# A change to a kernel

A Trainium2 kernel in raw Bass. Each change is traced through the code before it is run; then its result is given, and at the end why.

## The inputs

From the reference program:

~~~python
kernel_name = 'mk_macaron_d1_jaxref_r8_7b21a2'
_drawn_inputs = setup_inputs
def setup_inputs(seed: int=0):
    np.random.seed(seed)
    _w = jnp.asarray
    def _L0_attn_setup():
        import jax, jax.numpy as jnp
        import numpy as np
        HIDDEN = 256
        N_HEADS = 16
        N_KV_HEADS = 4
        HEAD_DIM = 128
        THETA = 10000.0
        MASK_NEG = -2.3819763e+38
        def apply_rotary_emb(x, theta=THETA):
            B, S, H, D = x.shape
            half = D // 2
            freqs = 1.0 / theta ** (jnp.arange(0, D, 2, dtype=jnp.float32) / D)
            ang = jnp.arange(S, dtype=jnp.float32)[:, None] * freqs[None, :]
            cos = jnp.cos(ang)[None, :, None, :]
            sin = jnp.sin(ang)[None, :, None, :]
            xf = x.astype(jnp.float32)
            x1, x2 = (xf[..., :half], xf[..., half:])
            real = x1 * cos - x2 * sin
            imag = x1 * sin + x2 * cos
            return jnp.concatenate([real, imag], axis=-1).astype(x.dtype)
        key = jax.random.key(seed)
        k1, k2, k3 = jax.random.split(key, 3)
        B, S = (2, 256)
        lim_qkv = 1.0 / np.sqrt(HIDDEN)
        lim_o = 1.0 / np.sqrt(N_HEADS * HEAD_DIM)
        x = jax.random.normal(k1, (B, S, HIDDEN), dtype=jnp.float32)
        Wqkv = jax.random.uniform(k2, (HIDDEN, (N_HEADS + 2 * N_KV_HEADS) * HEAD_DIM), minval=-lim_qkv, maxval=lim_qkv, dtype=jnp.float32)
        Wo = jax.random.uniform(k3, (N_HEADS * HEAD_DIM, HIDDEN), minval=-lim_o, maxval=lim_o, dtype=jnp.float32)
        return {'x': x, 'Wqkv': Wqkv, 'Wo': Wo}
    _L0_attn_in = _L0_attn_setup()
    def _L0_ffn_setup():
        import jax, jax.numpy as jnp
        import numpy as np
        B, T, D, F, E, K = (2, 128, 256, 96, 16, 2)
        key = jax.random.key(seed)
        k0, k1, k2, k3, k4 = jax.random.split(key, 5)
        scale = 0.02
        return {'x': jax.random.normal(k0, (B, T, D), dtype=jnp.float32), 'router_w': jax.random.normal(k1, (D, E), dtype=jnp.float32) * scale, 'gate_w': jax.random.normal(k2, (E, D, F), dtype=jnp.float32) * scale, 'up_w': jax.random.normal(k3, (E, D, F), dtype=jnp.float32) * scale, 'down_w': jax.random.normal(k4, (E, F, D), dtype=jnp.float32) * scale}
    _L0_ffn_in = _L0_ffn_setup()
    _d = {'L0_attn_x': _L0_attn_in['x'], 'L0_attn_Wqkv': _L0_attn_in['Wqkv'], 'L0_attn_Wo': _L0_attn_in['Wo'], 'L0_ffn_router_w': _L0_ffn_in['router_w'], 'L0_ffn_gate_w': _L0_ffn_in['gate_w'], 'L0_ffn_up_w': _L0_ffn_in['up_w'], 'L0_ffn_down_w': _L0_ffn_in['down_w']}
    _x0 = _d['L0_attn_x']
    _d['L0_attn_x'] = jax.random.normal(jax.random.fold_in(jax.random.key(seed), 1), (4, 512, 256), dtype=_x0.dtype)
    del _x0
    return _d
def setup_inputs(seed=0):
    import zlib
    import numpy as np
    out = dict(_drawn_inputs(seed))
    spreads = {}
    factors = {'L0_ffn_router_w': 8.0,
     'L0_ffn_gate_w': 7.789,
     'L0_ffn_up_w': 7.719,
     'L0_ffn_down_w': 7.69}
    for name, (base, spread) in spreads.items():
        noise = np.random.default_rng([zlib.crc32(name.encode()), seed]).standard_normal(out[name].shape)
        drawn = base * np.exp(spread * noise) if base else spread * noise
        out[name] = jnp.asarray(drawn.astype(out[name].dtype))
    for name, factor in factors.items():
        out[name] = (out[name] * factor).astype(out[name].dtype)
    return out
~~~

## The kernel

This version passes the check below. Parts that the changes do not touch are left out, as marked.

~~~python
from contextlib import ExitStack
import concourse.bass as bass
import numpy as np
from concourse import mybir
F32 = mybir.dt.float32
F32R = mybir.dt.float32r
BF16 = mybir.dt.bfloat16
I32 = mybir.dt.int32
U32 = mybir.dt.uint32
ALU = mybir.AluOpType
ACT = mybir.ActivationFunctionType
AX_X = mybir.AxisListType.X
# ... lines 13 to 15 left out
class Pool:
    def __init__(self, z, p, n, b0, b1, tiles, halves, at):
        self.p, self.n, self.b0, self.b1, self.tiles, self.halves, self.at = p, n, b0, b1, tiles, halves, at
# ... lines 19 to 24 left out
        self.ns = self.nr + z.E - 1
        self.end, self.left = tiles + self.ns, at + self.nr
class Sizes:
    def __init__(self, x, wqkv, wo, router, gate):
        self.B, self.S, self.D = x
# ... lines 30 to 43 left out
def program(nc, A, z, ctx):
    B, S, D, E, F, T, K, G, KV, N = z.B, z.S, z.D, z.E, z.F, z.T, z.K, z.G, z.KV, z.N
    pools = []
    for n, b0, b1 in ((0, 0, 1), (0, 1, B), (1, 0, B - 1), (1, B - 1, B)):
        before = pools[-1] if pools else None
# ... lines 49 to 52 left out
    TAB, TURNED = max(q.ns for q in pools), 5
    def sb(name, shape, dt, at=ctx):
        return at.enter_context(nc.sbuf_tensor("sb_" + name, shape, dt))
    def sem(name):
        return ctx.enter_context(nc.semaphore(name))
# ... lines 58 to 84 left out
    with ExitStack() as own:
# ... lines 86 to 89 left out
        C.update(placing(own, "C"))
# ... lines 91 to 106 left out
    with ExitStack() as own:
        xT = sb("xT", [P, TURNED, D + 1], F32, own)
# ... lines 109 to 111 left out
        O.update(placing(own, "O"))
# ... lines 113 to 121 left out
    ps = ctx.enter_context(nc.psum_tensor("ps", [P, 8, 512], F32))
    xs = [nc.dram_tensor(f"xs{n}", (pools[n].pairs, RW), F32) for n in range(2)]
    xs += [xs[1], xs[0]]
    ys = [nc.dram_tensor(f"ys{q.p}", (q.ns * P, D), F32) for q in pools]
    RING, XR, FR, GR = 8, 6, 4, 16
# ... lines 127 to 137 left out
    out_done = sem("out_done")
    stat_step = sem("stat_step")
    var_done = sem("var_done")
    power_done = sem("power_done")
    exponent_set = sem("exponent_set")
    xn_done = [sem(f"xn_done{p}") for p in range(4)]
    ln_done = sem("ln_done")
    lt_done = sem("lt_done")
    lx_done = sem("lx_done")
    logit_done = sem("logit_done")
    lcopy_done = sem("lcopy_done")
    gap_done = sem("gap_done")
    gtanh_done = sem("gtanh_done")
    rank_read = sem("rank_read")
    onehot_done = sem("onehot_done")
    rank_done = sem("rank_done")
    to_done = sem("to_done")
    pos_done = sem("pos_done")
    tab_done = sem("tab_done")
    weight_done = sem("weight_done")
    first_in = [sem(f"first_in{r}") for r in range(FR)]
    second_set = sem("second_set")
    scattered = [sem(f"scattered{p}") for p in range(4)]
    xg_in = [sem(f"xg_in{r}") for r in range(XR)]
# ... lines 162 to 167 stand in the diff
    h_done = sem("h_done")
    ht_ps = sem("ht_ps")
    ht_done = sem("ht_done")
    y_ps = sem("y_ps")
    y_evac = sem("y_evac")
    y_out = [sem(f"y_out{r}") for r in range(RING)]
    acc_in = [sem(f"acc_in{t}") for t in range(N)]
    gat_in = [sem(f"gat_in{r}") for r in range(GR)]
    gadd_done = sem("gadd_done")
    a0T_done = sem("a0T_done")
    ax_hi = sem("ax_hi")
    ax_lo = sem("ax_lo")
    axn_done = sem("axn_done")
    proj_done = sem("proj_done")
    proj_act = sem("proj_act")
    proj_dve = sem("proj_dve")
    rope_mul = sem("rope_mul")
    rope_sum = sem("rope_sum")
    q_hi = sem("q_hi")
    q_lo = sem("q_lo")
    s_done = sem("s_done")
    nmax_done = sem("nmax_done")
    exp_done = sem("exp_done")
    recip_done = sem("recip_done")
# ... lines 192 to 195 left out
    a_hi = sem("a_hi")
# ... lines 197 to 199 left out
    UB = KV * T
# ... lines 201 to 203 left out
    def tile_of(b, k):
        return LAST_TILES[k % T] if b == B - 1 and LAST_GROUP <= k < UB else k % T
# ... lines 206 to 208 left out
    def bank_of(m):
        return SBANK + (1 if m == UB * G - 1 else m % 3)
    def bank_before(m):
        M = UB * G
        return next(d for d in range(1, 9) if bank_of((m - d) % M) == bank_of(m % M))
    KCOL, VCOL, VALUES = G, G + 1, G + 2
    LAST_GROUP = UB - T
    LN_GROUP = KV - 2
    ORDER = {
# ... lines 218 to 220 left out
        S,2,3 V,1,0 W,0,0 S,3,0 J,0,3 W,0,1 V,1,1 T,2,0 T,2,1 J,0,5 S,3,1 S,3,2 V,2,0 J,0,6 S,3,3 T,2,2 W,1,0 V,2,1""",
        "act": """
        pt_hi,-1,0 exp,0,0 a_hi,-2,0 exp,0,1 pt_hi,-1,1 pt_hi,-1,2 Ja,0,4 exp,0,2 exp,0,3 pt_hi,-1,3 exp,1,0
        rope_hi,0,4 Ja,0,0 a_hi,-1,0 pt_hi,0,0 exp,1,1 exp,1,2 exp,1,3 rope_hi,0,0 Ja,0,1 pt_hi,1,0 a_hi,0,0 exp,2,0
        exp,2,1 exp,2,2 pt_hi,1,1 Ja,0,2 rope_hi,0,1 exp,2,3 exp,3,0 Ja,0,3 pt_hi,2,0 a_hi,1,0 rope_hi,0,2 Ja,0,5
        pt_hi,2,1 exp,3,1 exp,3,2 Ja,0,6 pt_hi,2,2 exp,3,3 rope_hi,0,3""",
        "dve": """
        pt_lo,-2,2 max,0,0 x_add2,-3,0 recip,-1,0 max,0,1 pt_lo,-1,0 x_add,-3,1 a_lo,-2,0 x_add2,-3,1 Jd,0,4
        pt_lo,-1,1 max,0,2 pt_lo,-1,2 max,0,3 x_add,-2,0 x_add2,-2,0 max,1,0 pt_lo,-1,3 recip,0,0 max,1,1 Jd,0,0
        x_add,-2,1 x_add2,-2,1 max,1,2 a_lo,-1,0 pt_lo,0,0 max,1,3 max,2,0 Jd,0,1 x_add,-1,0 max,2,1 x_add2,-1,0
        max,2,2 recip,1,0 pt_lo,1,0 x_add,-1,1 a_lo,0,0 x_add2,-1,1 Jd,0,2 pt_lo,1,1 x_add,0,0 x_add2,0,0 max,2,3
        max,3,0 Jd,0,3 recip,2,0 x_add,0,1 x_add2,0,1 a_lo,1,0 pt_lo,2,0 max,3,1 max,3,2 pt_lo,2,1 max,3,3 Jd,0,6
        x_add,1,0""",
        "pool": """
        PM,0,4 PL,0,4 PM,0,0 PL,0,0 PM,0,1 PL,0,1 PM,0,2 PM,0,3 PL,0,2 PL,0,3""",
    }
    ORDER_LAST = {
        "pe": """
        S,0,0 T,-1,0 S,0,1 V,-2,2 T,-1,1 T,-1,2 W,-3,1 V,-1,0 S,0,2 W,-2,0 T,-1,3 S,0,3 S,1,0 W,-2,1 S,1,1 V,-1,1
        V,-1,2 T,0,0 V,-1,3 S,1,2 S,1,3 T,0,1 T,0,2 W,-1,0 V,0,0 V,0,1 W,-1,1 S,2,0 V,0,2 S,2,1 T,1,0 S,2,2 T,1,1
        S,2,3 W,0,0 V,1,0 T,1,2 W,0,1 V,1,1 S,3,0 T,1,3 V,1,2 S,3,1 T,2,0 S,3,2 V,1,3 T,2,1 S,3,3 V,2,0 T,3,0 V,2,1
        W,1,0 X,3,0 X,3,1 W,1,1 W,2,0 V,3,0 W,2,1""",
        "act": """
# ... lines 244 to 250 stand in the diff
        pt_lo,0,0 a_lo,-1,0 max,1,1 pt_lo,0,1 max,1,2 x_add,-1,0 x_add2,-1,0 max,1,3 pt_lo,0,2 max,2,0 x_add,-1,1
        x_add2,-1,1 a_lo,0,0 max,2,1 pt_lo,1,0 pt_lo,1,1 max,2,2 max,2,3 x_add,0,0 recip,1,0 x_add2,0,0 pt_lo,1,2
        x_add,0,1 recip,2,0 pt_lo,1,3 max,3,0 x_add2,0,1 max,3,1 max,3,2 pt_lo,2,0 a_lo,1,0 max,3,3 pt_lo,2,1
        x_add,1,0 recip,3,0 a_lo,2,0 x_add2,1,0 pt_lo,3,0 x_add,1,1 x_add2,1,1 x_add,2,0 x_add2,2,0 a_lo,3,0
        x_add,2,1 x_add2,2,1""",
        "pool": "",
    }
    def group_order(engine, g, table=None, first=False):
        out, due = [], carried.get((engine, g - 1), [])
        for item in (table or ORDER)[engine].split():
            what, unit, n = item.split(",")
            k, n = int(unit) + g * T, int(n)
            out.append((what, k, n))
            due = [(wait - 1, w) for wait, w in due]
            if what == "recip":
                out += [("ln", k, step) for step in (LN_FIRST if first else LN_AT).get(k, ())]
            if g == LN_GROUP and what in ("J", "Ja", "Jd") and n == VALUES:
                due = [(after, (what, k, -1 - kk)) for kk, after in enumerate(AX_AFTER[what])]
            out += [w for wait, w in due if wait == 0]
            due = [(wait, w) for wait, w in due if wait > 0]
        carried[engine, g] = due
        return out
    AX_AFTER = {"J": (3, 7), "Ja": (2, 5), "Jd": (2, 6)}
# ... lines 274 to 280 left out
    def task_count(k, col):
        more, k = divmod(k, UB)
# ... lines 283 to 285 left out
        return G + 3 + more * JB[0] + n, G + 1 + more * JB[1] + ropes, G + 2 + more * JB[2] + dv
    def first_counts(r):
        return [r, min(r, G + 1), min(r, G + 1)]
    def counts_of(b, k, col, counts):
        return counts or [JB[i] * b + v for i, v in enumerate(task_count(k, col))]
    def values_use(g):
        if g == 0:
            return G + 2
        n = next(n for n, (k, c) in enumerate(order) if c == VALUES and k // T == g - 1)
        return G + 2 + sum(c != VCOL for _, c in order[:n + 1])
    def wo_bank(b, k, half):
        if half == 0 or b < B - 1 or not LAST_GROUP <= k < UB:
            return WBANK
        return OBANK if k == UB - 1 else JBANK
    AHEAD = 2
# ... lines 301 to 330 left out
        at = (col % 2) * D + k * P
# ... lines 332 to 334 left out
        at = (hq % 2) * D
# ... lines 336 to 338 left out
        at = (EVEN, ODD)[n] + 3
# ... lines 340 to 355 left out
    def block_rows(t):
        half, at = divmod(t % XR, XR // 2)
        home = xf[:].rearrange("p k s -> p (k s)") if half else work[:]
        return home[:, at * RW:(at + 1) * RW]
    KEPT = [(wF_flat, 20 * 512, RW, 0), (wF_flat, EVEN * 512, RW, pools[1].nr - 1), (wA_flat, 24 * 512, D, 0),
            (wF_flat, 32 * 512, D, 0)]
    def kept_block(q, r, width):
        flat, base, pitch, last = KEPT[q.p]
        at = base + pitch * (last - r if last else r)
        return flat[:, at:at + width]
    def block_of_visit(q, s, e):
        flat, base, pitch, last = KEPT[q.p]
        at = e * pitch + (base + (last - s) * pitch) if last else e * -pitch + (base + s * pitch)
# ... lines 369 to 372 left out
        at = 24 * 512 + 8 + q.t0 * RW if q.n == 0 else 36 * 512
# ... lines 374 to 412 left out
        at = 2 * P if q.nt == MT else 2 * P + MT * E
# ... lines 414 to 417 left out
    ONE_YBANK = pools[1].tiles + 21
# ... lines 419 to 431 left out
        at = t * E if q.p == 2 else (2 * h + t) * E
# ... lines 433 to 439 left out
    def x_at(t):
        return ps[:, XBANKS[t % 2], 0:K * P]
# ... lines 442 to 445 left out
    def y_bank(s):
        return YBANKS[s % 2] if s >= pools[2].tiles or s < ONE_YBANK else YBANKS[0]
# ... lines 448 to 457 left out
    def head_of(engine):
        ahead = [item for items in BESIDE.get(engine, {}).values() for item in items]
        return [item for item in group_order(engine, 0) if item[1] >= 0 and item not in ahead]
    def spread(items, extra, start=0.0, end=1.0):
        items = list(items)
        L = len(items)
        at = [int(L * (start + (end - start) * j / max(len(extra), 1))) for j in range(len(extra))]
        for j, (a, e) in enumerate(zip(at, extra)):
# ... lines 466 to 501 left out
    AFTER = {
# ... lines 503 to 505 left out
        "act": {0: {"exp,1,1": 8, "rope_hi,0,0": 9, "exp,2,2": 10, "rope_hi,0,1": 11},
               1: {"exp,0,3": 16, "a_hi,-1,0": 17},
               2: {"a_hi,-2,0": 18}},
# ... lines 509 to 521 left out
    def third_pool(engine, g, items):
        due = [(int(len(items) * (start + (end - start) * j / len(steps))), n)
               for start, end, steps in SHARES[engine].get(g, []) for j, n in enumerate(steps)]
        out, after = [], AFTER[engine].get(g, {})
        for at, (what, k, n) in enumerate(items):
# ... lines 527 to 539 left out
    def steps(n):
        first, second = pools[2 * n:2 * n + 2]
        if n == 0:
            for q in (first, second):
                for i in range(-2, q.ns + 2):
                    yield q, i, q.tiles + i
            return
        for i in range(-2, first.ns + second.ns + 2):
            q, at = (first, i) if i < first.ns else (second, i - first.ns)
            yield q, at, first.tiles + i
    def has_tile(q, at):
        if q.n == 0:
            return q.tiles <= at < q.end
        return pools[2].tiles <= at < pools[3].end
    STARTS = {-2: (0, 1), -1: (2, 3)}, {0: (2, 3), 1: (4, 5)}
    KEEPS = {-2: (0, 1), -1: (2, 3)}, {0: (2, 3), 2: (4, 5)}
    def turned_blocks(q, at):
        i = at - q.tiles if q.n == 0 else at - pools[2].tiles
# ... lines 558 to 562 left out
        elif q.n == 1 and 0 <= at + 4 - pools[3].tiles < pools[3].nr:
            out.append((pools[3], at + 4 - pools[3].tiles))
        return out
    def kept_blocks(q, at):
        i = at - q.tiles if q.n == 0 else at - pools[2].tiles
        out = [(q if q.n == 0 else pools[2], r) for r in KEEPS[q.n].get(i, ())]
        if q.n == 0 and 1 <= i and i + 3 < q.nr:
            out.append((q, i + 3))
        elif q.n == 1 and 3 <= i and i + 3 < pools[2].nr:
            out.append((pools[2], i + 3))
        elif q.n == 1 and 0 <= at + 3 - pools[3].tiles < pools[3].nr:
            out.append((pools[3], at + 3 - pools[3].tiles))
        return out
# ... lines 576 to 578 left out
        at = 36 * 512 + (s % RING) * D
        return wA_flat[:, at:at + D]
    def loaded(t):
        return 16 * (t // XR + 1)
# ... lines 583 to 608 left out
    NORMS = list(enumerate(NORMS))
    chain = {"n": 0, "norms": 0}
    block = ctx.enter_context(nc.Block())
    def gate_up_weights(engine, n):
        width = E * z.GU // GU_PARTS
        for i in range(GU_PARTS):
            engine.dma_start((wF_flat, wA_flat)[n][:, GU_AT[n] + i * width:GU_AT[n] + (i + 1) * width],
                             A["wgu"][:, i * width:(i + 1) * width]).then_inc(w_in[n], 16)
    def down_weights(engine, n):
        width = E * D // DN_PARTS
        for i in range(DN_PARTS):
            engine.dma_start(wF_flat[0:F, DN_AT[n] + i * width:DN_AT[n] + (i + 1) * width],
                             A["wdn"][:, i * width:(i + 1) * width]).then_inc(w_in[n], 16)
    @block.sync
    def _(sp):
        def router_constants(q):
            sp.dma_start(ROUTE[q.p]["cf"][:], A["cf"]).then_inc(cf_in, 16)
        def rank_constants(q):
            sp.dma_start(ROUTE[q.p]["cb"][:], A["cb"]).then_inc(cb_in, 16)
        def table_row(q):
            sp.wait_ge(tab_done, q.p + 1)
            sp.dma_start(row_tab[0:1, q.p % 2 * TAB:q.p % 2 * TAB + q.ns],
                         tab[0:q.ns, q.p:q.p + 1]).then_inc(row_tab_in[q.p], 16)
        def load_block(q, r):
            t = q.at + r
            if r == 0:
# ... lines 635 to 640 stand in the diff
            at = q.tiles + s
            sp.wait_ge(y_evac, at + 1)
            sp.dma_start(ys[q.p][s * P:(s + 1) * P, :], yo(at)).then_inc(y_out[at % RING], 16)
        def mask(n):
            sp.dma_start(mask_slots(n), A["mask"]).then_inc(mask_in[n], 16)
        def first_tiles():
            early, late = pools[0:2]
            for r in range(early.nr):
                load_block(early, r)
            for i in range(2, early.ns + 2):
                if i == 6:
                    table_row(late)
                store_tile(early, i - 2)
                if i == early.ns - RING + 1:
                    for r in range(XR):
                        load_block(late, r)
            for i in range(-2, late.ns + 2):
                if i >= 2:
                    store_tile(late, i - 2)
                for q, r in kept_blocks(late, late.tiles + i):
                    if r + XR < late.nr:
                        load_block(late, r + XR)
                if i == late.nr + E - 4:
                    sp.wait_ge(xt_done, late.tiles + late.nr + E - 5)
                    mask(0)
        def last_tiles(then):
            early, late = pools[2:4]
            blocks = [(early, r) for r in range(early.nr)] + [(late, r) for r in range(late.nr)]
            for r in range(XR):
                load_block(early, r)
            n = XR
            for i in range(late.end - early.tiles + 2):
                if i >= 2:
                    q = pool_of(early.tiles + i - 2)
                    store_tile(q, early.tiles + i - 2 - q.tiles)
                if i == XR:
                    then()
                elif i == early.ns - 12:
                    table_row(late)
                while n < len(blocks) and n < i + 3 + XR and (n < early.nr or i >= early.ns - 10 + n - early.nr):
                    load_block(*blocks[n])
                    n += 1
        for b in range(B):
            sp.dma_start(x[:, b], A["x"][b]).then_inc(x_in[b], 16)
            if b == 0:
                sp.dma_start(ident[:], A["ident"]).then_inc(ident_in, 16)
                router_constants(pools[0])
                rank_constants(pools[0])
        gate_up_weights(sp, 0)
        down_weights(sp, 0)
# ... lines 691 to 693 left out
        for r in range(RING):
            sp.wait_ge(y_out[r], stored(last_in(r, NFIRST)))
        for u in range(LATE, z.UA):
            sp.dma_start(unit(u)[2], A["wattn"][u]).then_inc(raw_in[u], 16)
        sp.wait_ge(proj_done, projected(0))
        router_constants(pools[2])
        sp.wait_ge(proj_done, projected(1))
        rank_constants(pools[2])
        sp.wait_ge(proj_done, projected(KV - 1))
        gate_up_weights(sp, 1)
        sp.wait_ge(pv_done, (B - 1) * PB + tiles_before(LAST_GROUP))
        down_weights(sp, 1)
        sp.wait_ge(wo_done, (G // 2) * ((B - 1) * UB + 2 * T))
        table_row(pools[2])
        sp.wait_ge(q_lo, (G + 1) * KV * B)
        def last_constants():
            sp.wait_ge(pt_done, B * PB)
# ... lines 711 to 713 left out
        for b in range(B - 1):
            sp.wait_ge(gadd_done, 2 * T * (b + 1))
            sp.dma_start(A["out"][b], x[:, b]).then_inc(out_done, 16)
        for t in range(T):
            sp.wait_ge(gadd_done, 2 * T * (B - 1) + 2 * (t + 1))
            sp.dma_start(A["out"][B - 1][:, t], x[:, B - 1, t]).then_inc(out_done, 16)
        sp.wait_ge(out_done, 16 * (B - 1 + T))
    @block.scalar
    def _(act):
        def load_unit(u):
            act.dma_start(unit(u)[2], A["wattn"][u]).then_inc(raw_in[u], 16)
        def weights(u):
            hi, rest, raw = unit(u)
            act.wait_ge(raw_in[u], 16)
            nc.scalar.activation(hi, raw, ACT.Copy).then_inc(w_hi, 1)
        def normalise(q, j):
            mv_q, rs_q = ROUTE[q.p]["mv"][:, 4], ROUTE[q.p]["rs"][:, 1]
            t = q.t0 + j
            if q.p < 2:
                act.wait_ge(ln_done, 1)
                at = t
            elif j < early.shape[2]:
                act.wait_ge(ln_done, 1 + j // T + 1)
                mv_q, rs_q, at = early[:, 0], early[:, 1], j
            else:
                act.wait_ge(ln_done, B)
                at = j - early.shape[2]
            if q.p == 2:
                act.wait_ge(proj_done, projected(0 if j < EARLY_ROWS else 1))
            nc.scalar.activation(row(q, j), x[:, t // T, t % T], ACT.Identity, bias=mv_q[:, at:at + 1],
                                 scale=rs_q[:, at:at + 1]).then_inc(xn_done[q.p], 1)
        def lx_copy(q, h):
            at = q.halves + h
            act.wait_ge(lt_done, at + 1)
            if at >= 2:
                act.wait_ge(logit_done, at if q.p == 2 else at - 1)
            nc.scalar.activation(lx(q, h), ps[:, lx_bank(q, h)], ACT.Copy).then_inc(lx_done, 1)
        def gap_tanh(q):
            act.wait_ge(gap_done, q.p + 1)
            nc.scalar.activation(gap(q, 1), gap(q, 0), ACT.Tanh, scale=-0.5).then_inc(gtanh_done, 1)
        visited = {}
# ... lines 755 to 769 stand in the diff
            block = block_of_visit(q, at, visited[at % 4])
            width = D + 1 if q.n == 0 else D
            nc.scalar.activation(xT[:, s % TURNED, 0:width], block, ACT.Copy).then_inc(xt_done, 1)
        def keep(q, r):
            t = q.at + r
            act.wait_ge(xt_ps, t + 1)
            nc.scalar.activation(kept_block(q, r, D), x_at(t), ACT.Copy).then_inc(xt_kept, 1)
        def silu(s):
            act.wait_ge(gu_done, s + 1)
            nc.scalar.activation(sg[:, s % 2], gu_ps(s)[:, 0:F], ACT.Silu).then_inc(silu_done, 1)
        def h_copy(s):
            act.wait_ge(ht_ps, s + 1)
            if s >= 2:
                act.wait_ge(y_ps, s - 1)
            nc.scalar.activation(hT[0:F, s % 2], h_at(s), ACT.Copy).then_inc(ht_done, 1)
        def first_head(i):
            if i in (24, 25):
                kk = i - 24
                act.wait_ge(a0T_done, 1)
                nc.scalar.activation(xh_at(kk), ps[:, A0BANKS[kk]], ACT.Copy).then_inc(ax_hi, 1)
            r = projected_at(i - 3)
            if r is not None and r <= G:
                rope_hi(0, -1, FIRST[r], counts=first_counts(r))
            r = projected_at(i - 1)
            if r is not None:
                task(0, -1, FIRST[r], counts=first_counts(r))
        def experts(n):
# ... lines 797 to 803 stand in the diff
                own = n == 0 and has_tile(q, at)
                if own and split_at(at) is not None:
                    weights(split_at(at))
                if own and load_at(at) is not None:
                    load_unit(load_at(at))
                elif at == 0:
                    act.dma_start(cos[:], A["cos"]).then_inc(tab_in, 16)
                elif at == 2:
                    act.dma_start(sin[:], A["sin"]).then_inc(tab_in, 16)
                if q.p == 1:
                    first_head(i)
                    if i == q.ns - 1:
                        nc.scalar.activation(spare[:, 0:1], exponent[:, 0:1], ACT.Exp)
                elif q.p == 2 and i in (7, 8):
                    lx_copy(pools[3], i - 7)
                elif q.p == 2 and i == 18:
                    gap_tanh(pools[3])
        def ax_part(b, kk, n):
            act.wait_ge(proj_done, n + 1)
            nc.scalar.activation(xh_at(kk), ps[:, JBANK], ACT.Copy).then_inc(proj_act, 1)
        def task(b, k, col, counts=None):
            c = counts_of(b, k, col, counts)
            bank = bank_of_task(k, c)
            if col < 0:
# ... lines 828 to 830 left out
            if col == VCOL:
                act.wait_ge(rope_sum, c[1] - slot_left(col))
                nc.scalar.activation(ropeB[:, rope_slot(col)], ps[:, bank], ACT.Copy).then_inc(proj_act, 1)
                return
            if col == VALUES:
                if k >= 0:
                    act.wait_ge(pv_done, b * PB + max(tiles_before(g * T - T), 1))
                nc.scalar.activation(v_at(g, 0), ps[:, bank], ACT.Copy).then_inc(proj_act, 1)
# ... lines 839 to 845 left out
            nc.scalar.activation(ropeB[0:HP, slot], ps[HP:P, bank], ACT.Copy, scale=scale)
            nc.scalar.activation(ropeB[HP:P, slot], ps[0:HP, bank], ACT.Copy, scale=scale).then_inc(proj_act, 1)
        def rope_hi(b, k, col, counts=None):
# ... lines 849 to 851 left out
            if k >= 0:
                act.wait_ge(s_done, b * UB * G + max((g - 1) * T * G, 1))
# ... lines 854 to 856 left out
            nc.scalar.activation(first, whole[:, 0:P], ACT.Copy)
            nc.scalar.activation(dst[:, part], whole[:, part], ACT.Copy).then_inc(q_hi, 1)
        def exp(b, k, h):
            i = tile_of(b, k)
            m = b * UB * G + k * G + h
# ... lines 862 to 865 left out
        def pt_his(b, k, j):
            tb = tiles_before(k, b) + j
            n = b * PB + tb
            act.wait_ge(pt_done, n + 1)
            if not (b == 0 and tb < 4):
                act.wait_ge(pv_done, b * PB + max(tb - 3, 1))
            nc.scalar.activation(pT_at(tb, 0), ps[:, TBANK + tb % 2], ACT.Copy).then_inc(pt_hi, 1)
        def a_his(b, k):
            act.wait_ge(pv_done, b * PB + tiles_before(k + 1, b))
            if not (b == 0 and k < 2):
                act.wait_ge(wo_done, (G // 2) * (b * UB + k - 1))
            nc.scalar.activation(a_at(k, 0), ps[:, OBANK], ACT.Copy).then_inc(a_hi, 1)
        def do(b, items):
            for what, k, n in items:
                if what == "exp":
                    exp(b, k, n)
                elif what == "pt_hi":
                    pt_his(b, k, n)
                elif what == "a_hi":
                    a_his(b, k)
                elif what == "Ja":
                    task(b, k, n)
                elif what == "rope_hi":
                    rope_hi(b, k, n)
                elif what == "weights":
# ... lines 891 to 896 stand in the diff
                    normalise(pools[2], n)
                elif n < 12:
                    lx_copy(pools[2], n - 8)
                elif n < 16:
                    normalise(pools[2], n - 4)
                elif n < 18:
                    lx_copy(pools[2], n - 12)
                else:
                    gap_tanh(pools[2])
        for h in range(pools[0].nh):
            lx_copy(pools[0], h)
        for j in range(4):
            normalise(pools[1], j)
        gap_tanh(pools[0])
        lx_copy(pools[1], 0)
        for j in (4, 5):
            normalise(pools[1], j)
        lx_copy(pools[1], 1)
        for j in (6, 7):
            normalise(pools[1], j)
        for h in range(2, pools[1].nh):
            lx_copy(pools[1], h)
        gap_tanh(pools[1])
        experts(0)
# ... lines 921 to 925 left out
    @block.vector
    def _(dve):
# ... lines 928 to 967 left out
        def rows(q, first, last):
            r = ROUTE[q.p]
            if q.p == 3:
                dve.wait_ge(wo_done, (G // 2) * B * UB)
# ... lines 972 to 1053 left out
            link(nc.vector.tensor_reduce(r["cnt"][:, 0:1], scratch, AX_X, ALU.add))
            nc.vector.tensor_scalar(tab[:, q.p:q.p + 1], r["cnt"][:, 0:1], -1.0, None, ALU.add).then_inc(tab_done, 1)
        def shares(q):
            dve.wait_ge(gtanh_done, q.p + 1)
            tanh = gap(q, 1)
            step(nc.vector.tensor_scalar(row_weights(q), tanh, 0.25, 0.25, ALU.mult, ALU.add))
            nc.vector.tensor_scalar(wgt[:, q.t0:q.t0 + q.nt], tanh, -0.25, 0.25, ALU.mult, ALU.add)\
              .then_inc(weight_done, 1)
            settle()
        def weights_low(u):
            hi, rest, raw = unit(u)
            dve.wait_ge(w_hi, u + 1)
            nc.vector.tensor_tensor(rest, raw, hi.bitcast(F32), ALU.subtract).then_inc(w_lo, 1)
        def h(s):
            dve.wait_ge(silu_done, s + 1)
            nc.vector.tensor_tensor(sg[:, s % 2], sg[:, s % 2], gu_ps(s)[:, F:2 * F], ALU.mult).then_inc(h_done, 1)
        def evacuate(q, s):
            dve.wait_ge(y_ps, s + 1)
            if s >= RING:
                dve.wait_ge(y_out[s % RING], stored(s - RING))
            if q.n == 1:
                nc.vector.tensor_copy(yo(s), y_at(s)).then_inc(y_evac, 1)
                return
            nc.vector.tensor_scalar(yo(s), y_at(s), xT[:, s % TURNED, D:D + 1], None, ALU.mult).then_inc(y_evac, 1)
# ... lines 1078 to 1083 stand in the diff
            ins.then_inc(xt_kept, 1)
        def first_norm(i):
            for t in {16: (0, 1), 17: (2,), 18: (3,)}.get(i, ()):
                dve.wait_ge(acc_in[t], accumulated(1))
                norm_stats(stats, 0, t, t)
            if i == 19:
                mean_start(stats, mv)
                rsqrt_start(mv, rs)
            elif i == 21:
                rsqrt_step(rs)
            if i in (21, 22):
                for t in range(2 * (i - 21), 2 * (i - 20)):
                    ins = nc.vector.tensor_scalar(a0_row(t), x[:, 0, t], mv[:, 0, t:t + 1], rs[:, 1, t:t + 1],
                                                  ALU.subtract, ALU.mult)
                ins.then_inc(axn_done, 1)
            elif i == 25:
                for kk in range(K):
                    dve.wait_ge(ax_hi, kk + 1)
                    nc.vector.tensor_tensor(xl_at(kk), ps[:, A0BANKS[kk]], xh_at(kk).bitcast(F32), ALU.subtract)\
                      .then_inc(ax_lo, 1)
                dve.wait_ge(tab_in, 32)
            r = projected_at(i - 4)
            if r is not None and r <= G:
                rope_lo(r)
            r = projected_at(i)
            if r is not None and r <= G:
                task(0, -1, FIRST[r], counts=first_counts(r))
            elif projected_at(i - 1) == G + 2:
                task(0, -1, VALUES, counts=first_counts(G + 2))
        def last_pool(i):
            q, r = pools[3], O
            m, s = r["mv"][:, :, 0:T], r["rs"][:, :, 0:T]
            if i in (0, 1):
                norm_stats(r["stats"][:], B - 1, 2 * i, 2 * i)
                norm_stats(r["stats"][:], B - 1, 2 * i + 1, 2 * i + 1)
            elif i == 2:
                mean_start(r["stats"][:, 0:T], m)
            elif i == 3:
                rsqrt_start(m, s)
                rsqrt_step(s)
            elif i in (4, 5):
                rows(q, 2 * (i - 4), 2 * (i - 3))
            elif i == 11:
                route(q, 0)
            elif 12 <= i < 18:
                route(q, i - 11)
            elif i == 19:
                shares(q)
                places(q, 0)
            elif 20 <= i < 23:
# ... lines 1134 to 1156 stand in the diff
                    visits(pools[1])
                if q.p == 1:
                    first_norm(i)
                    do(0, BESIDE["dve"].get(i - q.ns, []))
                elif q.p == 2:
                    last_pool(i)
                elif q.p == 3 and ADD_FROM <= i:
                    gather_add(i - ADD_FROM)
        def gather_add(j):
            t, k = pair(1, j)
            xs_t = x[:, t // T, t % T]
            dve.wait_ge(gat_in[j % GR], 16 * (j // GR + 1))
            if k == 1:
                dve.wait_ge(gadd_done, j)
            q = pools[2] if t < pools[3].t0 else pools[3]
            share = wgt[:, t:t + 1] if k else row_weights(q)[:, t - q.t0:t - q.t0 + 1]
            nc.vector.scalar_tensor_tensor(xs_t, gathered(j), share, xs_t, ALU.mult, ALU.add).then_inc(gadd_done, 1)
        def third(n):
            q, r = pools[2], C
            m, s = r["mv"][:, :, 0:T], r["rs"][:, :, 0:T]
            if n < 2:
                if n == 0:
                    dve.wait_ge(proj_done, projected(0))
                    dve.wait_ge(xadd_done, G * UB * (B - 1))
# ... lines 1181 to 1202 left out
        def early_norm(b, n):
            if n < 2:
                if n == 0:
                    dve.wait_ge(xadd_done, G * UB * (b + 1))
# ... lines 1207 to 1243 left out
        def maximum(b, k, h):
            i = tile_of(b, k)
            m = b * UB * G + k * G + h
# ... lines 1247 to 1254 left out
            scores = ps[:, bank_of((k * G + h) % (UB * G)), 0:(i + 1) * P].rearrange("p (a c) -> p a c", a=parts)
# ... lines 1256 to 1263 left out
        def reciprocal_sum(b, k):
            dve.wait_ge(exp_done, b * UB * G + (k + 1) * G)
            if not (b == 0 and k < 4):
                dve.wait_ge(xadd_done, G * UB * b + G * (k - 3))
            nc.vector.reciprocal(rinv[:, k % 4], ssum[:, k % 2]).then_inc(recip_done, 1)
        def a_los(b, k):
            dve.wait_ge(a_hi, b * UB + k + 1)
            nc.vector.tensor_tensor(a_at(k, 1), ps[:, OBANK], a_at(k, 0).bitcast(F32), ALU.subtract).then_inc(a_lo, 1)
        def x_add(b, k, h):
            dve.wait_ge(wo_done, (G // 2) * (b * UB + k) + h // 2 + 1)
            dve.wait_ge(recip_done, b * UB + k + 1)
            if not (b == 0 and k == 0 and h == 0):
                dve.wait_ge(xadd_done, G * (b * UB + k) + h)
            b, k_own = (b + k // UB, k % UB) if k >= 0 else (b - 1, k % UB)
            at = (h % 2) * D
            i = tile_of(b, k_own)
            nc.vector.scalar_tensor_tensor(x[:, b, i], ps[:, wo_bank(b, k, h // 2), at:at + D], rinv[:, k % 4, h:h + 1],
                                           x[:, b, i], ALU.mult, ALU.add).then_inc(xadd_done, 1)
        def do(b, items):
            for what, k, n in items:
# ... lines 1284 to 1291 left out
                elif what in ("x_add", "x_add2"):
                    x_add(b, k, 2 * n + (what == "x_add2"))
# ... lines 1294 to 1358 left out
        for j in range(pools[3].ns + 2 - ADD_FROM, 2 * N):
            gather_add(j)
    @block.gpsimd
    def _(pool):
# ... lines 1363 to 1368 left out
        def scatter(q, n, k):
            if n == 0 and k == 0:
                pool.wait_ge(weight_done, q.p + 1)
                pool.wait_ge(to_done, q.p + 1)
                pool.wait_ge(xt_ps, pools[1].left)
                pool.wait_ge(xn_done[q.p], q.nt)
            elif q.p == 3 and n > 0 and k == 0:
                pool.wait_ge(y_evac, q.tiles - RESULTS_LEFT + 2 * n)
            nc.gpsimd.indirect_dma_start(out=xs[q.p][:], out_offset=place_of(q, k, n), in_=rows_of(q)[:, n],
                                         in_offset=None).then_inc(scattered[q.p], 16)
        def scatter_parts(q):
# ... lines 1380 to 1382 left out
            for part, rows in enumerate(parts):
# ... lines 1384 to 1390 left out
            for part, rows in enumerate(parts):
# ... lines 1392 to 1398 left out
        def gather(n, j):
# ... lines 1400 to 1406 left out
            if n == 1:
                if q.p == 2:
                    pool.wait_ge(y_evac, pools[3].tiles + min(j + 1, pools[3].ns - 1))
# ... lines 1410 to 1471 left out
    @block.tensor
    def _(pe):
# ... lines 1474 to 1500 left out
                    columns = router_w(q, k).rearrange("p (o e) -> p o e", o=1).broadcast_to([P, P // E, E])
                    ins = mm(logits_of(q, h, t), lx(q, h)[:, (t * K + k) * P:(t * K + k + 1) * P], columns,
                             k == 0, k == K - 1)
            ins.then_inc(logit_done, 1)
            if q.p == 2:
                third["logits"] = copies(q, h)
        def ranks(q):
            pe.wait_ge(onehot_done, q.p + 1)
            if q.p > 0:
                pe.wait_ge(rank_read, q.p)
            if q.p == 2:
                pe.wait_ge(pt_lo, third_tile(RANKS))
                third["ranks"] = q.p + 1
            R = ranks_at(q)
            mm(R, upper(q), onehot(q, 0), True, False)
            by_tile = onehot(q, 1).rearrange("p (e t) -> p e t", e=E)
            mm(R.rearrange("p (e t) -> p e t", e=E)[:, :, 1:q.nt], ones(q), by_tile[:, :, 0:q.nt - 1], False, True)
            mm(counts_at(q), ones(q), by_tile[:, :, q.nt - 1], True, True).then_inc(rank_done, 1)
        def expert_of(q, s):
            return nc.values_load(tab[s:s + 1, q.p:q.p + 1], engines=[mybir.EngineType.PE], min_val=max(s - q.nr + 1, 0),
                                  max_val=min(s, E - 1),
                                  skip_runtime_bounds_check_because="an expert's first visit comes after its number of visits")
        def turn(q, r):
            t = q.at + r
            pe.wait_ge(xg_in[t % XR], loaded(t))
            if t >= 2:
                pe.wait_ge(xt_kept, t if t == pools[2].at + AHEAD else t - 1)
            for k in range(K):
                ins = nc.tensor.transpose(x_at(t)[:, k * P:(k + 1) * P], block_rows(t)[:, k * P:(k + 1) * P], ident[:])
            ins.then_inc(xt_ps, 1)
        def gate_up(q, s, e):
            pe.wait_ge(xt_done, s + 1)
            if s == 0:
                pe.wait_ge(lcopy_done, copies(pools[1], 0))
            for k in range(K):
                ins = mm(gu_ps(s)[:, 0:2 * F], xT[:, s % TURNED, k * P:(k + 1) * P], gu_w(q.n, e * z.GU + k * 2 * F, 2 * F),
                         k == 0, k == K - 1)
            ins.then_inc(gu_done, 1)
        def h_transpose(s):
            pe.wait_ge(h_done, s + 1)
            nc.tensor.transpose(h_at(s), sg[:, s % 2], ident[:]).then_inc(ht_ps, 1)
        def down(q, s, e):
            pe.wait_ge(ht_done, s + 1)
            if s == 1:
                pe.wait_ge(rank_read, 2)
            elif s == pools[2].tiles:
                pe.wait_ge(xadd_done, G * UB * B - G // 2)
            elif s == pools[2].tiles + 1:
                pe.wait_ge(xadd_done, G * UB * B)
            if s >= 2:
                pe.wait_ge(y_evac, s - 1 if y_bank(s) != y_bank(s - 1) else s)
            mm(y_at(s), hT[0:F, s % 2], dn_w(q.n, e * D, D), True, True).then_inc(y_ps, 1)
        def beside(q, i):
            if q.p == 1 and i - q.ns in BESIDE["pe"]:
                do(0, BESIDE["pe"][i - q.ns])
            elif q.p == 1 and i == 23:
                pe.wait_ge(axn_done, 2)
                pe.wait_ge(y_evac, ONE_YBANK)
# ... lines 1559 to 1570 left out
            elif q.p == 2 and i == 0:
                project(B - 1, UB - 1, 0)
                project(B - 1, UB - 1, 1)
# ... lines 1574 to 1579 left out
        def experts(n):
            e = {}
            def load_expert(at):
                q = pool_of(at)
                if at == q.tiles:
                    pe.wait_ge(tab_done, q.p + 1)
                e[at] = expert_of(q, at - q.tiles)
            load_expert(pools[2 * n].tiles)
            for q, i, at in steps(n):
                if has_tile(q, at):
                    gate_up(q, at, e[at])
                for block in turned_blocks(q, at):
                    turn(*block)
                if has_tile(q, at) and at + 1 < pools[2 * n + 1].end:
                    load_expert(at + 1)
                if has_tile(q, at - 2):
                    down(q, at - 2, e[at - 2])
                if has_tile(q, at - 1):
# ... lines 1598 to 1632 left out
        def scores_of(b, k, h):
# ... lines 1634 to 1636 left out
            if not (b == 0 and m < 3):
                pe.wait_ge(nmax_done, b * UB * G + m - bank_before(m) + 1)
            if u < 2:
                pe.wait_ge(q_hi if i == 0 else q_lo, (G + 1) * (KV * b + g) + 2 + h)
            o = ps[:, bank_of(m % (UB * G)), 0:(i + 1) * P]
# ... lines 1642 to 1649 left out
        def prob_transposes(b, k, j):
# ... lines 1651 to 1657 left out
            for h in range(G):
                if j == 0:
                    pe.wait_ge(exp_done, b * UB * G + k * G + h + 1)
# ... lines 1661 to 1663 left out
        def values_of(b, k, j):
# ... lines 1665 to 1668 left out
            if j == 0:
                if not (b == 0 and k == 0):
                    pe.wait_ge(a_lo, b * UB + k)
# ... lines 1672 to 1678 left out
        def project(b, k, half):
            g = (k // T) % KV
            pe.wait_ge(a_lo, b * UB + k + 1)
            if b == 0 and k == 0 and half == 0:
                pe.wait_ge(y_evac, NFIRST)
            elif wo_bank(b, k, half) == JBANK and k == LAST_GROUP:
                pe.wait_ge(proj_act, projected(KV - 1))
                pe.wait_ge(proj_dve, G + 2 + JB[2] * (B - 1) + sum(n >= 0 and n != VCOL and u < LAST_GROUP for u, n in order))
            elif b == B - 1 and LAST_GROUP < k and wo_bank(b, k, half) != OBANK:
                pe.wait_ge(xadd_done, G * (b * UB + k - 1) + 2 * half + 2)
            elif wo_bank(b, k, half) == WBANK:
                pe.wait_ge(xadd_done, G * (b * UB + k) + 2 * half)
            if b == 0 and k == 3 * T and half == 0:
                pe.wait_ge(w_lo, z.UA)
            for h in (2 * half, 2 * half + 1):
                o = ps[:, wo_bank(b, k, half), (h % 2) * D:(h % 2) * D + D]
# ... lines 1695 to 1699 left out
        def do(b, items):
            for what, k, n in items:
# ... lines 1702 to 1711 left out
                elif what == "X":
# ... lines 1713 to 1741 left out
def layouts(L0_attn_x, L0_attn_Wqkv, L0_attn_Wo, L0_ffn_router_w, L0_ffn_gate_w, L0_ffn_up_w, L0_ffn_down_w):
# ... lines 1743 to 1747 left out
    B, S, D, T, K, H, KV, G, E, F, N = z.B, z.S, z.D, z.T, z.K, z.H, z.KV, z.G, z.E, z.F, z.N
# ... lines 1749 to 1753 left out
    half = P // 2
# ... lines 1755 to 1786 left out
~~~

## The check

Each version is built for the chip and then run in the instruction-level simulator with its race detector on. The run must end, and the outputs must be finite and agree with the reference within bounds. A version can fail by a data race, a semaphore race, a deadlock, NaN or inf, wrong values, a read of memory that it has not written, or a refusal by the build. The simulator fills memory that was never written with NaN and refuses most reads of bytes that still belong to an earlier tile. The race detector takes semaphore waits and drains, with what follows from them, as order. Queue order serves between TensorE's matmuls and transposes, except in the row-tile case below; on another engine it does not order a compute instruction's write after an earlier compute instruction's read, whatever the distance. It also counts as data races, when nothing orders them, two engines on one PSUM bank and 32-partition quadrant, reads included; two matmuls from different row tiles of one tiling mode into one bank and quadrant; and two Pool instructions in which different Q7 cores both read or both write the same 16 partitions, the cores being counted from each operand's start partition. A wait on an engine's compute instruction covers its earlier compute instructions. Most reads of SBUF or PSUM bytes last written under another tensor's name are refused, padding included.

## Change 1, to the kernel above

~~~diff
--- before.py
+++ after.py
@@ -162,6 +162,7 @@
     row_tab_in = [sem(f"row_tab_in{p}") for p in range(4)]
     xt_ps = sem("xt_ps")
     xt_kept = sem("xt_kept")
+    weight_read = sem("weight_read")
     xt_done = sem("xt_done")
     gu_done = sem("gu_done")
     silu_done = sem("silu_done")
@@ -244,7 +245,7 @@
         pt_hi,-1,0 a_hi,-2,0 pt_hi,-1,1 pt_hi,-1,2 exp,0,0 exp,0,1 exp,0,2 pt_hi,-1,3 exp,0,3 pt_hi,0,0 a_hi,-1,0
         exp,1,0 pt_hi,0,1 exp,1,1 exp,1,2 pt_hi,0,2 exp,1,3 a_hi,0,0 exp,2,0 pt_hi,1,0 pt_hi,1,1 pt_hi,1,2 exp,2,1
         exp,2,2 exp,2,3 pt_hi,1,3 pt_hi,2,0 exp,3,0 a_hi,1,0 pt_hi,2,1 exp,3,1 exp,3,2 exp,3,3 a_hi,2,0 pt_hi,3,0
-        X,3,0 a_hi,3,0 X,3,1 silu,3,0""",
+        X,3,0 Y,3,0 X,3,1 a_hi,3,0 Y,3,1 silu,3,0""",
         "dve": """
         pt_lo,-2,2 max,0,0 recip,-1,0 max,0,1 x_add2,-3,0 pt_lo,-1,0 a_lo,-2,0 x_add,-3,1 x_add2,-3,1 pt_lo,-1,1
         pt_lo,-1,2 max,0,2 x_add,-2,0 x_add2,-2,0 max,0,3 recip,0,0 pt_lo,-1,3 max,1,0 x_add,-2,1 x_add2,-2,1
@@ -635,6 +636,8 @@
                 sp.wait_ge(scattered[q.p], 16 * q.nt * (1 if q.n == 0 else 2))
             if t >= XR:
                 sp.wait_ge(xt_kept, t - XR + 1)
+            if q.n == 0 and r == XR:
+                sp.wait_ge(weight_read, q.p + 1)
             width = RW if q.n == 0 else D
             sp.dma_start(block_rows(t)[:, 0:width], xs[q.p][r * P:(r + 1) * P, 0:width]).then_inc(xg_in[t % XR], 16)
         def store_tile(q, s):
@@ -755,15 +758,25 @@
         def visit(q, s):
             at = s - q.tiles
             if at == 0:
+                act.wait_ge(*((xt_ps, q.at + 1) if q.n == 0 else (xt_kept, q.at + 1)))
+                if s >= TURNED:
+                    act.wait_ge(y_evac, s - TURNED + 1)
+                block = x_at(q.at) if q.n == 0 else kept_block(q, 0, D)
+                nc.scalar.activation(xT[:, s % TURNED, 0:D], block, ACT.Copy).then_inc(xt_done, 1)
+                if q.n == 0:
+                    nc.scalar.activation(xT[:, s % TURNED, D:D + 1], block_rows(q.at)[:, D:D + 1], ACT.Copy)\
+                      .then_inc(weight_read, 1)
+                return
+            if at == 1:
                 act.wait_ge(row_tab_in[q.p], 16)
-            if at % 4 == 0:
-                more = min(4, q.ns - at)
+            if at % 4 == 0 or at == 1:
+                more = min(4 - at % 4, q.ns - at)
                 own = row_tab[0:1, q.p % 2 * TAB + at:q.p % 2 * TAB + at + more]
                 _, values = nc.values_load_multi_w_load_instructions(
                     own, engines=[mybir.EngineType.Activation], min_val=max(at - q.nr + 1, 0),
                     max_val=min(at + more - 1, E - 1),
                     skip_runtime_bounds_check_because="an expert's first visit comes after its number of visits")
-                visited.update(enumerate(values))
+                visited.update(enumerate(values, at % 4))
             act.wait_ge(xt_kept, q.at + min(at, q.nr - 1) + 1)
             if s >= TURNED:
                 act.wait_ge(y_evac, s - TURNED + 1)
@@ -797,7 +810,7 @@
             for q, i, at in steps(n):
                 if has_tile(q, at):
                     silu(at)
-                if has_tile(q, at + 2):
+                if has_tile(q, at + 2) and (n == 0 or i + 2 >= AHEAD or q.p == 3):
                     visit(pool_of(at + 2), at + 2)
                 if has_tile(q, at - 1):
                     h_copy(at - 1)
@@ -891,6 +904,8 @@
                     weights(n)
                 elif what == "X":
                     keep(pools[2], n)
+                elif what == "Y":
+                    visit(pools[2], pools[2].tiles + n)
                 elif what == "silu":
                     nc.scalar.activation(spare[:, 1:2], exponent[:, 0:1], ACT.Silu)
                 elif n < 8:
@@ -1078,6 +1093,8 @@
         def keep(q, r):
             t = q.at + r
             dve.wait_ge(xt_ps, t + 1)
+            if r == 0 and q.n == 0:
+                dve.wait_ge(xt_done, q.tiles + 1)
             ins = nc.vector.tensor_copy(kept_block(q, r, D), x_at(t))
             if q.n == 0:
                 ins = nc.vector.tensor_copy(kept_block(q, r, RW)[:, D:RW], block_rows(t)[:, D:RW])
@@ -1134,23 +1151,19 @@
                 places(q, i - 19)
         def experts(n):
             for q, i, at in steps(n):
-                if q.p == 2 and i == 0:
-                    x_add(B - 1, UB - 1, 0)
-                    x_add(B - 1, UB - 1, 1)
+                if not (q.p == 2 and i == 0):
+                    for block in kept_blocks(q, at):
+                        keep(*block)
                 if has_tile(q, at):
                     h(at)
-                if q.p == 2 and i <= 2:
+                if q.p == 2 and i == 0:
                     for block in kept_blocks(q, at):
                         keep(*block)
-                if q.p == 2 and i == 0:
-                    x_add(B - 1, UB - 1, 2)
-                    x_add(B - 1, UB - 1, 3)
+                    for half in range(4):
+                        x_add(B - 1, UB - 1, half)
                     dve.wait_ge(xadd_done, G * UB * B)
                 if has_tile(q, at - 2):
                     evacuate(pool_of(at - 2), at - 2)
-                if not (q.p == 2 and i <= 2):
-                    for block in kept_blocks(q, at):
-                        keep(*block)
                 if n == 0 and has_tile(q, at) and split_at(at - 1) is not None:
                     weights_low(split_at(at - 1))
                 if q.p == 0 and i == 3:
~~~

### Trace

1. Hunks in order.
- New semaphore `weight_read`.
- `ORDER_LAST["act"]`: `Y,3,0` and `Y,3,1` added, `a_hi,3,0` moved after `X,3,1`.
- SP `load_block`: waits `weight_read >= q.p+1` when `q.n == 0 and r == XR`; touches `block_rows`.
- ACT `visit`: new `at == 0` path writing `xT[:, s % TURNED]` from `x_at(q.at)` (PSUM, `XBANKS`) or `kept_block(q, 0, D)`, then column D from `block_rows(q.at)`; register load moves to `at == 1`.
- ACT `experts`: skips some visits when `n == 1`.
- ACT `do`: `Y` calls `visit(pools[2], pools[2].tiles + n)`.
- DVE `keep`: waits `xt_done >= q.tiles+1` for `r == 0`, `q.n == 0`.
- DVE `experts`: keeps move ahead of `h(at)`; four `x_add` follow the keeps at `q.p == 2, i == 0`.

2. PSUM read of `x_at(q.at)` by ACT, pools 0 and 1. PE `turn` writes it and increments `xt_ps`; ACT waits `xt_ps >= q.at+1`. Can DVE's `keep(q, 0)` read that bank at the same time? The Trainium skill, PSUM — Partial Sum Buffer, counts read against read as a collision. `dve.wait_ge(xt_done, q.tiles + 1)` puts DVE after this visit's first activation, the only PSUM read. PE rewrites the bank at `t = q.at+2` after `xt_kept >= q.at+1`, incremented by that same keep. Both pairs are ordered.

3. Column D read of `block_rows(q.at)`. Writer: the DMA on `xg_in`, which PE's `turn` waits for before `xt_ps`. Next writer: `load_block(q, XR)`, `t = q.at+6`, same slot mod 6. It waits `weight_read >= 1` for pool 0 and `>= 2` for pool 1; ACT increments once per pool, in order. If pool 0 had `nr <= 6`, the overwriter would be a pool-1 block behind `xt_kept` of `t-5`; `nr` is left out. With pool 0 holding 512 tokens × 2 choices, 8 blocks is what the `r + XR < late.nr` pattern suggests, and the wait then fires.

4. Who orders the write of `xT[:, slot, D:D+1]` before its reader? The reader is DVE `evacuate`: `tensor_scalar(yo(s), y_at(s), xT[:, s % TURNED, D:D + 1], ...)`, behind `y_ps >= s+1`. For s = 0: `gate_up(0)` waits `xt_done >= 1`, which comes from the first activation only, and so does not cover the column write. The chain continues: `down(0)` waits `ht_done >= 1`, incremented by ACT `h_copy(0)` at step i = 1, an instruction later than the column write of step i = −2. A wait on an engine's compute instruction covers its earlier compute instructions, so `y_ps >= 1` follows the column write. The same holds for pool 1's first tile. The earlier reader of that slot, `evacuate(s-5)`, is covered by `act.wait_ge(y_evac, s - TURNED + 1)`.

5. Is block 0 with expert 0 the right content for `at == 0`? The old bounds were `min_val=max(at - q.nr + 1, 0)`; PE's `expert_of` has `max_val=min(s, E - 1)`, which is 0 at s = 0. `block_of_visit` with s = 0, e = 0 gives `base` or `base + last*pitch`, equal to `kept_block(q, 0, ·)`. For n = 0 that block is DVE's copy of `x_at(t)` plus `block_rows(t)[:, D:RW]`, the two new sources.

6. Register loads. At = 1: `more = min(3, ·)`, entries 1..3 go to keys 1, 2, 3. At = 4: four entries, keys 0..3. At 5 reads key 1, refreshed at 4. `row_tab_in[q.p]` is awaited at at = 1, before the first load. For pool 2 this happens in `Y,3,1`; `table_row(pools[2])` is issued after `wo_done` for `(B-1)*UB + 8` units, before the end of the last group (k = 12..15), and depends on nothing behind `Y`.

7. Visit counts for n = 1. Steps i = −2, −1 have `i + 2` = 0, 1, below `AHEAD` = 2, with `q.p == 2`: skipped, replaced by `Y,3,0` and `Y,3,1`. From i = 0 visits resume at tile 2. For pool 3, i restarts at 0 and the condition holds. `xt_done` still counts one per tile, in tile order.

8. `Y` waits. `Y,3,0` waits `xt_kept >= pools[2].at+1`, incremented by `X,3,0` just before it on ACT; `Y,3,1` waits `at+2`, from `X,3,1`. The `y_evac >= s-4` waits refer to pool-1 tiles, long finished. PE order is `X,3,0 X,3,1 W,1,1 W,2,0 V,3,0`; `X,3,1` on PE waits `xt_kept >= t-1`, already met, so ACT's `X,3,1` needs nothing from `a_hi,3,0`. `a_hi,3,0` waits `V,3,0`, which needs `pt_hi,3,0`, issued earlier. No cycle forms.

9. Does the earlier write of `xT` collide with an aliased buffer? `xT` lives in its own `ExitStack` scope, and what shares those bytes is left out. On ACT the visits moved ahead of only `a_hi,3,0`, `silu,3,0` and nothing at i = −2. PE's `V,3,0`, `W,2,·` and DVE's tail may now run alongside `Y,3,0`; whether their operands overlap `xT` is not shown.

10. DVE reorder, n = 0. Step −2: `keep(0)` waits ACT visit 0, which waits PE's turn of block 0 (`STARTS` −2: 0, 1). Step i ≥ 1: `keep(i+3)` precedes `h(i)` and needs `turn(i+3)`; the pattern at `at + 4` has PE turning i+4 at step i, so block i+3 came at step i−1, waiting `xt_kept` for block i+1, kept at step i−2. Pool 1's start: ACT visit waits `y_evac >= s-4`; DVE evacuated through pool 0's last tile at step `ns+1`, before `keep(pool1, 0)`. Progress holds.

11. Earlier keeps overwrite `kept_block` sooner relative to `h` and `evacuate`. Pool 1's step −2 keeps follow all of pool 0's evacuations on DVE as before. Within a pool each r has its own address. For pool 3, `KEPT[3]` is at `wF_flat` 32·512 and `KEPT[2]` in `wA_flat`, separate tensors. Prior tenants of these bytes are left out; the shift is one `h`/`evacuate` pair.

12. n = 1, i = 0. PE: `gate_up(0)`, turns 2 and 3, then `project(B-1, UB-1, ·)`. Turn 2 waits `xt_kept >= t` (both ACT keeps), turn 3 waits `t-1`, the same value. DVE: `h(0)`, `keep(2)`, `keep(3)`, `x_add` 0..3 waiting `wo_done`. Project half 0 uses `WBANK` and waits `xadd_done` of unit k−1, done in `ORDER_LAST`; half 1 uses `OBANK` after `a_lo`. Neither needs a step-0 DVE instruction. The final `xadd_done` wait remains. At i = 2, `keep(4)`, `keep(5)` precede `h(2)`: turns 4, 5 come at PE step 1, waiting keeps 2 and 3. `down(0)` at step 2 waits `xadd_done`, produced in step 0. At i = 3, `keep(6)` needs turn 6, which waits keep 4 of step 2; its PE step is left out but fits the pattern.

13. Weighing. No certain fault appears in the printed lines. Possible ones rest on unseen layout, chiefly the earlier `xT` write in `Y,3,0`. The riskiest new visible access is ACT's PSUM read of `x_at(q.at)`, closed by `dve.wait_ge(xt_done, q.tiles + 1)`; the split column write is closed through `pe.wait_ge(ht_done, s + 1)`. The forecast is a pass.

Verdict before the run: it passes the check (chance of passing: 70 in 100).

### Result

The version passed the check.

## Why change 1 passed

A near version failed with a data race:

~~~text
PsumBankConflict: PSUM bank conflict (core 0): DVE READ(ps) and the earlier Activation READ(ps) both use PSUM bank 0, partitions 0-31, and nothing orders them: the earlier instruction is Activation instruction #19 and engine DVE is only synchronized with Activation instructions through #18.
Prior Instruction I-539 : ACT Activation wait:S[xt_ps]>=1 out=[dt.float32@sb_xT_set:[[1285, 128], [1, 256]]] in=[dt.float32@ps_set:[[4096, 128], [1, 256]], 0, 1, 0] func=ActivationFunctionType.Copy  update:S[xt_done]++1
Current Instruction I-5091 : DVE TensorCopy wait:S[xt_ps]>=1 out=[dt.float32@sb_wF_raw_set+10240:[[20480, 128], [1, 256]]] in=[dt.float32@ps_set:[[4096, 128], [1, 256]]] 
~~~

From that version to this one:

~~~diff
--- before.py
+++ after.py
@@ -758,16 +758,17 @@
         def visit(q, s):
             at = s - q.tiles
-            if at == 0 and q.p < 3:
-                act.wait_ge(xt_ps, q.at + 1)
+            if at == 0:
+                act.wait_ge(*((xt_ps, q.at + 1) if q.n == 0 else (xt_kept, q.at + 1)))
                 if s >= TURNED:
                     act.wait_ge(y_evac, s - TURNED + 1)
-                nc.scalar.activation(xT[:, s % TURNED, 0:D], x_at(q.at), ACT.Copy).then_inc(xt_done, 1)
+                block = x_at(q.at) if q.n == 0 else kept_block(q, 0, D)
+                nc.scalar.activation(xT[:, s % TURNED, 0:D], block, ACT.Copy).then_inc(xt_done, 1)
                 if q.n == 0:
                     nc.scalar.activation(xT[:, s % TURNED, D:D + 1], block_rows(q.at)[:, D:D + 1], ACT.Copy)\
                       .then_inc(weight_read, 1)
                 return
-            if at == (1 if q.p < 3 else 0):
+            if at == 1:
                 act.wait_ge(row_tab_in[q.p], 16)
-            if at % 4 == 0 or at == 1 and q.p < 3:
+            if at % 4 == 0 or at == 1:
                 more = min(4 - at % 4, q.ns - at)
                 own = row_tab[0:1, q.p % 2 * TAB + at:q.p % 2 * TAB + at + more]
@@ -1093,4 +1094,6 @@
             t = q.at + r
             dve.wait_ge(xt_ps, t + 1)
+            if r == 0 and q.n == 0:
+                dve.wait_ge(xt_done, q.tiles + 1)
             ins = nc.vector.tensor_copy(kept_block(q, r, D), x_at(t))
             if q.n == 0:
@@ -1536,6 +1539,4 @@
             if t >= 2:
                 pe.wait_ge(xt_kept, t if t == pools[2].at + AHEAD else t - 1)
-            if r == AHEAD and q.p < 3:
-                pe.wait_ge(xt_done, q.tiles + 1)
             for k in range(K):
                 ins = nc.tensor.transpose(x_at(t)[:, k * P:(k + 1) * P], block_rows(t)[:, k * P:(k + 1) * P], ident[:])
~~~

The weakest place is the new ScalarE read of PSUM in `visit` at `at == 0`, `x_at(q.at)`, because DVE's `keep(q, 0)` copies the same `x_at(t)` and both are released by the same `xt_ps` value. The rule that decides the case comes from the Trainium skill, PSUM — Partial Sum Buffer: two engines on one bank and quadrant collide, read against read included. The message applies the same rule.

The near version shows the unguarded pair. I-539 (ACT, updating `xt_done`) and I-5091 (DVE TensorCopy) both carry only `wait:S[xt_ps]>=1` and both read bank 0. Its `pe.wait_ge(xt_done, q.tiles + 1)` in `turn` held back only TensorE's rewrite of the bank and left DVE free.

The passing version has `dve.wait_ge(xt_done, q.tiles + 1)` in `keep` for `r == 0 and q.n == 0`. For pool 0 that is `xt_done >= 1`, the increment on the ACT copy itself. TensorE's rewrite at `t = q.at + 2` waits `xt_kept >= q.at + 1`, which that keep increments, so the PE wait became unnecessary. For `q.n == 1` the visit reads `kept_block(q, 0, D)` in SBUF after `xt_kept`, so it does not read PSUM.

Before the change `visit` read only SBUF, so no such pair existed. On a chip neither version was run.

The trace in hindsight. Step 2 decided it: it named the ACT and DVE reads of `x_at(q.at)` and the `xt_done` wait that orders them.

Step 9 is false in "ahead of only `a_hi,3,0`, `silu,3,0`": `Y,3,0` also precedes `X,3,1` now. Step 8 holds in "already met": `t-1` there equals `pools[2].at`, the count that the last keep of pool 1 reaches. Step 10 is off in "kept at step i−2" for i = 2: `KEEPS` has block 3 kept at step −1, one step earlier, which leaves its conclusion standing. 

Step 3 guessed `nr` = 8. Steps 9 and 11 rested on left-out layout; steps 10 and 12 inferred unprinted PE turn steps. The simulator pass settles those doubts for the check: no aliasing race on `xT` or `kept_block`, no deadlock.

To carry over. When a change gives a PSUM tile a second reading engine, check that one read is ordered after the other by a wait or a drain, or what follows from them, as here by a wait on the other reader's completion semaphore; a shared wait on the producer, or a wait placed on the next writer, does not separate the two reads.
